# A change to a kernel

A Trainium2 kernel in Tile for eight cores. Each change is traced through the code before it is run; then its result is given, and at the end why.

## The inputs

From the reference program:

~~~python
kernel_name = 'mk_adaln_d1_jaxref_r8_3ce4e8'
_drawn_inputs = setup_float32
def setup_float32(seed: int=0):
    np.random.seed(seed)
    _w = jnp.asarray
    def _L0_attn_setup():
        import jax, jax.numpy as jnp
        import numpy as np
        B, S, D = (4, 256, 128)
        H = 16
        HD = D // H
        key = jax.random.key(0)
        ks = jax.random.split(key, 5)
        x = jax.random.normal(ks[0], (B, S, D), dtype=jnp.float32)
        w_qkv = jax.random.normal(ks[1], (3 * D, D), dtype=jnp.float32) * (1.0 / np.sqrt(D))
        b_qkv = jax.random.normal(ks[2], (3 * D,), dtype=jnp.float32) * 0.01
        w_out = jax.random.normal(ks[3], (D, D), dtype=jnp.float32) * (1.0 / np.sqrt(D))
        b_out = jax.random.normal(ks[4], (D,), dtype=jnp.float32) * 0.01
        return {'x': x, 'w_qkv': w_qkv, 'b_qkv': b_qkv, 'w_out': w_out, 'b_out': b_out}
    _L0_attn_in = _L0_attn_setup()
    def _L0_ffn_setup():
        import jax, jax.numpy as jnp
        import numpy as np
        import math
        DMODEL = 128
        DFF = 512
        NUM_EXPERTS = 8
        TOPK = 2
        CAP_FACTOR = 1.25
        EPS = 1.1920929e-07
        def _trunc_normal(key, shape, fan_in, scale=1.0):
            std = scale * (1.0 / fan_in) ** 0.5
            return jax.random.truncated_normal(key, -2.0, 2.0, shape, jnp.float32) * std
        key = jax.random.key(0)
        ks = jax.random.split(key, 5)
        return {'x': jax.random.normal(ks[0], (2, 256, DMODEL), jnp.float32), 'router_weight': _trunc_normal(ks[1], (NUM_EXPERTS, DMODEL), DMODEL), 'ff_pre_act_weight': _trunc_normal(ks[2], (NUM_EXPERTS, DFF, DMODEL), DMODEL), 'gate_weight': _trunc_normal(ks[3], (NUM_EXPERTS, DFF, DMODEL), DMODEL), 'ff_post_act_weight': _trunc_normal(ks[4], (NUM_EXPERTS, DMODEL, DFF), DFF)}
    _L0_ffn_in = _L0_ffn_setup()
    _L0_c = _w((lambda *s: np.random.randn(*s).astype(np.float32) * 0.05)(4, 128))
    _L0_wmod = _w((lambda *s: np.random.randn(*s).astype(np.float32) * 0.05)(128, 6 * 128) * 128 ** (-0.5))
    _d = {'L0_attn_x': _L0_attn_in['x'], 'L0_attn_w_qkv': _L0_attn_in['w_qkv'], 'L0_attn_b_qkv': _L0_attn_in['b_qkv'], 'L0_attn_w_out': _L0_attn_in['w_out'], 'L0_attn_b_out': _L0_attn_in['b_out'], 'L0_ffn_router_weight': _L0_ffn_in['router_weight'], 'L0_ffn_ff_pre_act_weight': _L0_ffn_in['ff_pre_act_weight'], 'L0_ffn_gate_weight': _L0_ffn_in['gate_weight'], 'L0_ffn_ff_post_act_weight': _L0_ffn_in['ff_post_act_weight'], 'L0_c': _L0_c, 'L0_wmod': _L0_wmod}
    _x0 = _d['L0_attn_x']
    _d['L0_attn_x'] = jax.random.normal(jax.random.fold_in(jax.random.key(0), 1), (4, 1024, 128), dtype=_x0.dtype)
    del _x0
    return _d
def setup_float32(seed=0):
    import zlib
    import numpy as np
    out = dict(_drawn_inputs(seed))
    spreads = {}
    factors = {'L0_attn_b_qkv': 8.0, 'L0_attn_b_out': 8.0}
    for name, (base, spread) in spreads.items():
        noise = np.random.default_rng([zlib.crc32(name.encode()), seed]).standard_normal(out[name].shape)
        drawn = base * np.exp(spread * noise) if base else spread * noise
        out[name] = jnp.asarray(drawn.astype(out[name].dtype))
    for name, factor in factors.items():
        out[name] = (out[name] * factor).astype(out[name].dtype)
    return out
def setup_inputs():
    return {k: jnp.asarray(v).astype(jnp.bfloat16) for k, v in setup_float32(0).items()}
~~~

## The kernel

This version passes the check below. Parts that the changes do not touch are left out, as marked.

~~~python
import contextlib
import numpy as np
import ml_dtypes
import concourse.bass as bass
import concourse.tile as tile
from concourse import mybir
from concourse.kernels.custom_comms.mesh import tile_mesh_allgather_device
F32 = mybir.dt.float32
BF = mybir.dt.bfloat16
ALU = mybir.AluOpType
ACTF = mybir.ActivationFunctionType
AX = mybir.AxisListType
GROUPS = [list(range(8))]
ALLC = ("core_a", "core_b", "hbm")
NEG = -1.0e30
CAP = 64
def input_shard_spec():
    return {
        "L0_attn_x": (("core_a", "core_b"), None, None),
        "L0_c": (("core_a", "core_b"), None),
        "L0_ffn_ff_pre_act_weight": (ALLC, None, None),
        "L0_ffn_gate_weight": (ALLC, None, None),
        "L0_ffn_ff_post_act_weight": (ALLC, None, None),
    }
def _consts():
    ident = np.eye(128, dtype=np.float32)
    tri = np.triu(np.ones((128, 128), np.float32), 1)
    iota = np.tile(np.arange(1, CAP + 1, dtype=np.float32)[None, :], (128, 1))
# ... lines 29 to 46 left out
def _slow_consts():
# ... lines 48 to 53 left out
    lower = np.tile(np.tril(np.ones((8, 8), np.float32), -1).reshape(1, 64), (128, 1))
# ... lines 55 to 67 left out
def kernel(tc, ins, outs):
# ... lines 69 to 88 left out
    wd_d = nc.dram_tensor("wscratch", [128, 8, 32], F32)
    with (
        contextlib.ExitStack() as stack,
        tc.tile_pool(name="const", bufs=1) as cp,
        tc.tile_pool(name="work", bufs=2) as wp,
        tc.tile_pool(name="small", bufs=3) as sp,
        tc.tile_pool(name="pp", bufs=4) as ppool,
        tc.tile_pool(name="psS", bufs=2, space=bass.MemoryType.PSUM) as psS,
        tc.tile_pool(name="psG", bufs=1, space=bass.MemoryType.PSUM) as psG,
        tc.tile_pool(name="psY", bufs=1, space=bass.MemoryType.PSUM) as psY,
        tc.tile_pool(name="psM", bufs=1, space=bass.MemoryType.PSUM) as psM,
    ):
        dum = cp.tile([128, 1], F32, name="dum")
        half = cp.tile([128, 1], F32, name="half")
        xt = cp.tile([128, 8, 128], BF, name="xt")
        xn = x_d[0].rearrange("(j t) d -> t j d", t=128)
        cc_ = cp.tile([128, 1], BF, name="ccol")
        wmod = cp.tile([128, 768], BF, name="wmod")
        cs0 = cp.tile([128, 144], BF, name="cs0")
        cs1 = cp.tile([128, 320], BF, name="cs1")
        ident, hm16 = cs0[:, 0:128], cs0[:, 128:144]
        tri, iota1, ones = cs1[:, 0:128], cs1[:, 128:192], cs1[:, 192:320]
        wq_n = cp.tile([128, 3, 128], BF, name="wq_n")
        bq = cp.tile([128, 4], BF, name="bq")
        cper = cp.tile([128, 256], BF, name="cper")
        perm, mk128 = cper[:, 0:128], cper[:, 128:256]
        we_n = cp.tile([128, 3, 512], BF, name="we_n")
        xv2 = x_d[0].rearrange("(m q t) d -> t q m d", t=2, q=128)
        xo = cp.tile([128, 4, 128], BF, name="xo")
        wo_n = cp.tile([128, 128], BF, name="wo_n")
        rw_n = cp.tile([8, 128], BF, name="rw_n")
        V = cp.tile([128, 8, 16, 9], BF, name="V")
        mine = [cp.tile([128, 128], BF, name=f"mine{i}") for i in range(4)]
        every = [cp.tile([128, 8, 128], BF, name=f"every{i}") for i in range(4)]
        wmine = cp.tile([128, 1536], BF, name="wmine")
        wall = cp.tile([128, 8, 1536], BF, name="wall")
        mhalf = half[:]
        ok = cp.tile([128, 4, 40], BF, name="ok")
        stat = cp.tile([128, 16], BF, name="stat")
        statall = cp.tile([128, 8, 16], BF, name="statall")
        flag = cp.tile([128, 1], mybir.dt.int32, name="flag")
        cc = stack.enter_context(tc.collective(replica_groups=GROUPS, shared_outs=[wall[:], statall[:]] + [t[:] for t in every], sems=6))
        wsem, gsem, *osem = cc.sems
        ET = mybir.EngineType
# ... lines 133 to 138 left out
        wz = cp.tile([128, 512], BF, name="wz")
        nc.vector.memset(wz[:], 0.0)
        def warm(k, n=512):
            wt = psS.tile([128, 2, 512], F32, name="warm", tag="S")
            for _ in range(k):
                nc.tensor.matmul(wt[:, 0, 0:n], lhsT=wz[:, 0:128], rhs=wz[:, 0:n], start=True, stop=True, skip_group_check=True)
# ... lines 145 to 169 left out
        st = cp.tile([128, 8, 6], F32, name="st1")
        mv = cp.tile([128, 8, 2], F32, name="mv1")
        rstd = cp.tile([128, 8], F32, name="rstd1")
        ve = cp.tile([128, 8], F32, name="ve1")
        xh = cp.tile([128, 8, 128], BF, name="xh")
        hT = cp.tile([128, 8, 128], BF, name="hT")
        QT = cp.tile([128, 512], BF, name="QT")
        KT = cp.tile([128, 1024], BF, name="KT")
        Qb = cp.tile([128, 4, 16, 128], BF, name="Qb")
        wT = cp.tile([128, 3, 128], BF, name="wT")
        mod = cp.tile([128, 8], F32, name="mod")
        oc = cp.tile([128, 2], F32, name="oc")
        qb = cp.tile([128, 2], F32, name="qb")
        gg = cp.tile([128, 2], F32, name="gg")
        hm = cp.tile([128, 16, 128], BF, name="hm_x")
        def gg_chain():
            sgn = sp.tile([128, 2], F32, name="sgn")
            gv = mod[:, 2:6:3]
            nc.vector.tensor_scalar(sgn[:], gv, 0.0, 2.0, ALU.is_ge, ALU.mult)
            nc.vector.tensor_scalar(sgn[:], sgn[:], -1.0, None, ALU.add)
            nc.vector.tensor_tensor(gg[:], gv, sgn[:], ALU.mult)
            nc.vector.scalar_tensor_tensor(gg[:], gg[:], 0.25, sgn[:], ALU.max, ALU.mult)
        def ln_stats(a, b):
            for j in range(a, b):
                nc.vector.bn_stats(st[:, j], xt[:, j])
            for j in range(a, b):
                nc.vector.bn_aggr(mv[:, j], st[:, j])
            nc.vector.tensor_scalar(ve[:, a:b], mv[:, a:b, 1], 1e-5, None, ALU.add)
            nc.gpsimd.tensor_tensor(rstd[:, a:b], ve[:, a:b], mhalf.to_broadcast([128, b - a]), ALU.pow)
        def ln_xh(a, b):
            for j in range(a, b):
                nc.vector.tensor_scalar(xh[:, j], xt[:, j], mv[:, j, 0:1], rstd[:, j : j + 1], ALU.subtract, ALU.mult)
        def perm_mm(tp, a, b):
            for j in range(a, b):
                nc.tensor.matmul(tp[:, (j - a) * 128 : (j - a + 1) * 128], lhsT=xh[:, j], rhs=perm, start=True, stop=True, skip_group_check=True)
        def q_mm(ps, i):
            nc.tensor.matmul(ps[:, 0:128], lhsT=wT[:, 0], rhs=hT[:, 2 * i : 2 * i + 2, 0:64], start=True, stop=True, skip_group_check=True)
        def qb_mul(eng, i, a, b):
            eng.tensor_tensor(Qb[:, i, a:b], QT[:, i * 128 : (i + 1) * 128].unsqueeze(1).to_broadcast([128, b - a, 128]), hm[:, a:b], ALU.mult)
        def v_evac(eng, ps, a, b):
            o, n = V[:, a:b, :, 0:8], ps.rearrange("p (j h e) -> p j h e", j=b - a, h=16)
            if eng is nc.scalar:
                eng.activation(o, n, ACTF.Copy)
            else:
                eng.tensor_copy(o, n)
        th = sp.tile([128, 1], F32, name="cth")
        nc.scalar.activation(th[:], cc_[:], ACTF.Tanh, scale=0.5)
        ln_stats(0, 2)
        th2 = sp.tile([128, 1], F32, name="cth2")
        nc.vector.tensor_scalar(th2[:], th[:], 0.5, 0.5, ALU.mult, ALU.add)
        sc = sp.tile([128, 1], BF, name="csil")
        nc.vector.tensor_tensor(sc[:], th2[:], cc_[:], ALU.mult)
        modp = psM.tile([128, 512], F32, name="m", tag="m")
        tpw = psG.tile([128, 1024], BF, name="tpw", tag="g")
# ... lines 224 to 237 left out
        Pd = [cp.tile([128, 2, 512], BF, name=f"Pd{n}") for n in range(4)]
        P0 = [cp.tile([128, 2, 512], BF, name=f"P0{n}") for n in range(3)]
        for t in P0:
            nc.gpsimd.memset(t[:, :, 0:64], 0.0)
            nc.gpsimd.memset(t[:, :, 256:320], 0.0)
        nc.gpsimd.memset(V[:, :, :, 8:9], 1.0)
        warm(1, 128)
        ps0 = psS.tile([128, 1024], F32, name="ps0", tag="S")
        ps1 = psS.tile([128, 1024], F32, name="ps1", tag="S")
        perm_mm(ps0, 0, 2)
        nc.scalar.activation(hT[:, 0:2].rearrange("p a b -> p (a b)"), ps0[:, 0:256], ACTF.Identity, bias=mod[:, 0:1], scale=oc[:, 0:1])
        nc.scalar.activation(hm[:, 8:12], hm16[:, 8:12].unsqueeze(2).to_broadcast([128, 4, 128]), ACTF.Copy)
        nc.tensor.matmul(ps1[:, 0:512], lhsT=wz[:, 0:128], rhs=wz[:], start=True, stop=True, skip_group_check=True)
        q_mm(ps1[:, 0:128], 0)
        nc.tensor.matmul(ps1[:, 512:768], lhsT=wT[:, 1], rhs=hT[:, 0:2].rearrange("p a b -> p (a b)"), start=True, stop=True, skip_group_check=True)
        for j in range(2):
            nc.tensor.matmul(ps0[:, 512 + j * 128 : 640 + j * 128], lhsT=hT[:, j], rhs=wT[:, 2], start=True, stop=True, skip_group_check=True)
        nc.scalar.activation(QT[:, 0:128], ps1[:, 0:128], ACTF.Identity, bias=qb[:, 0:1], scale=8.0 ** -0.5)
        nc.vector.tensor_scalar(KT[:, 0:256], ps1[:, 512:768], qb[:, 1:2], None, ALU.add)
        qb_mul(nc.vector, 0, 0, 4)
        nc.scalar.activation(hm[:, 12:16], hm16[:, 12:16].unsqueeze(2).to_broadcast([128, 4, 128]), ACTF.Copy)
        v_evac(nc.scalar, ps0[:, 512:768], 0, 2)
        for z in range(1, 4):
            qb_mul(nc.vector, 0, 4 * z, 4 * z + 4)
        ln_xh(2, 4)
        for t in Pd:
            nc.gpsimd.memset(t[:, :, 0:64], 0.0)
        woT = cp.tile([128, 136], BF, name="woT")
        rwT = woT[:, 128:136]
        dgs = cp.tile([128, 128], BF, name="dgs")
        gbb = cp.tile([128, 128], F32, name="gbb")
        rwo = cp.tile([128, 16], BF, name="rwo")
        cst = cp.tile([128, 8], F32, name="cst")
        def prep(a, b, tiles, late):
            n = b - a
            if late:
                ln_stats(a, b)
                yield 1, False, False
                ln_xh(a, b)
            ps = psG.tile([128, 512], F32, name="psx", tag="g")
            perm_mm(ps, a, b)
            o = hT[:, a:b].rearrange("p a b -> p (a b)")
            if late:
                yield 1, False, False
            nc.scalar.activation(o, ps[:, 0 : n * 128], ACTF.Identity, bias=mod[:, 0:1], scale=oc[:, 0:1])
            yield 1, False, False
            nt = len(tiles) * 128
            psv = psG.tile([128, 512], F32, name="psv", tag="p")
            psq = psv[:, 256:512]
            for t, i in enumerate(tiles):
                q_mm(psq[:, t * 128 : t * 128 + 128], i)
            nc.tensor.matmul(ps[:, 0 : n * 128], lhsT=wT[:, 1], rhs=o, start=True, stop=True, skip_group_check=True)
            for j in range(a, b):
                nc.tensor.matmul(psv[:, (j - a) * 128 : 128 + (j - a) * 128], lhsT=hT[:, j], rhs=wT[:, 2], start=True, stop=True, skip_group_check=True)
            yield 1, False, False
            q0 = tiles[0] * 128
            nc.scalar.activation(QT[:, q0 : q0 + nt], psq[:, 0:nt], ACTF.Identity, bias=qb[:, 0:1], scale=8.0 ** -0.5)
            nc.vector.tensor_scalar(KT[:, a * 128 : b * 128], ps[:, 0 : n * 128], qb[:, 1:2], None, ALU.add)
            v_evac(nc.scalar, psv[:, 0 : n * 128], a, b)
            if tiles[0] == 3:
                add(qb3(), 1)
            elif late:
                qb_mul(nc.vector, 2, 0, 4)
                qb_mul(nc.gpsimd, 2, 8, 12)
                yield 1, False, False
                qb_mul(nc.vector, 2, 4, 8)
                qb_mul(nc.gpsimd, 2, 12, 16)
                add(preps[3])
            else:
                for z in range(4):
                    qb_mul(nc.vector, tiles[0], 4 * z, 4 * z + 4)
                add(preps[2])
        def qb3():
            qb_mul(nc.gpsimd, 3, 0, 4)
            qb_mul(nc.vector, 3, 8, 12)
            yield 1, False, False
            qb_mul(nc.gpsimd, 3, 4, 8)
            yield 1, False, False
            qb_mul(nc.vector, 3, 12, 16)
            yield 1, False, False
        def misc_setup():
            wo_s = cp.tile([128, 128], BF, name="wo_s")
            nc.vector.tensor_scalar(wo_s[:], wo_n[:], gg[:, 0:1], None, ALU.mult)
            dg = cp.tile([128, 128], BF, name="dg")
            nc.vector.tensor_scalar(dg[:], ident, gg[:, 1:2], None, ALU.mult)
            bog = sp.tile([128, 2], F32, name="bog")
            nc.vector.tensor_tensor(bog[:, 0:1], bq[:, 3:4], gg[:, 0:1], ALU.mult)
            yield 1, True, False
            tp = psM.tile([128, 1024], BF, name="m", tag="m")
# ... lines 327 to 332 left out
            bcp = psM.tile([128, 512], F32, name="m", tag="m")
# ... lines 334 to 342 left out
        def weights():
            for m in range(3):
                yield 0, True, False
                tp = psM.tile([128, 1024], BF, name="m", tag="m")
                for c in range(4):
                    nc.tensor.transpose(tp[:, c * 128 : (c + 1) * 128], we_n[:, m, c * 128 : (c + 1) * 128], ident)
                yield 1, False, True
                nc.scalar.activation(wmine[:, m * 512 : (m + 1) * 512], tp[:, 0:512], ACTF.Copy)
            yield 1, False, False
            cc.remote_dma_broadcast_einops(wall[:], wmine[:], remote_sem=wsem, repeat="R p f -> S p R f")
            cc.wait_inc(wsem, 16, acquire=[wall[:]], expected_ns=9000)
            yield 1, False, False
# ... lines 355 to 403 left out
        def ydum(k):
            nc.tensor.matmul(ybank[:, 144 : 144 + k], lhsT=wz[:, 0:128], rhs=wz[:, 0:k], start=False, stop=True, skip_group_check=True)
        def emit_qk(u):
            i, pieces = u[0], u[1]
            S = psS.tile([128, 2, 512], F32, name="Sc", tag="S")
# ... lines 409 to 421 left out
        def emit_exp(u, S):
            pt = u[2]
            if pt is None:
                pt = ppool.tile([128, 2, 512], BF, name="Pf")
            nc.scalar.activation(u[3](pt), u[3](S), ACTF.Exp)
            return pt
        def emit_mask(u, pt):
            for (eng, sl, m_) in u[4]:
                eng.tensor_tensor(sl(pt), sl(pt), m_, ALU.mult)
        def emit_pv(u, pt, y, first):
            for (bk, col, h, j, qo, w) in u[1]:
                nc.tensor.matmul(
                    y[:, h, :], lhsT=pt[:, bk, col + w - 128 : col + w], rhs=V[:, j, h, :],
                    start=first, stop=True, skip_group_check=True,
                )
                first = False
        def post(i, y):
            def mt(dt=F32):
                if i == 3:
                    z = psS.tile([128, 1024 if dt == F32 else 2048], dt, name="mS", tag="S")
                    return z
                return psM.tile([128, 512 if dt == F32 else 1024], dt, name="m", tag="m")
            hold = i < 3
            wm = warm
            def ok_d():
                nc.gpsimd.tensor_scalar(ok[:, i, 0:16], rD[:], 1e-30, None, ALU.is_ge)
                nc.gpsimd.tensor_scalar(ok[:, i, 16:32], rD[:], 1e25, None, ALU.is_le)
            def ok_m():
                nc.gpsimd.tensor_scalar(ok[:, i, 32:40], pm[:], float(CAP), None, ALU.is_le)
                nc.gpsimd.tensor_tensor(stat[:, 0:8], stat[:, 0:8], M[:], ALU.add)
            if i == 3:
                rD = sp.tile([128, 16], F32, name="rD")
                nc.vector.reciprocal(rD[:], y[:, :, 8])
                yn = wp.tile([128, 16, 8], BF, name="yn")
# ... lines 456 to 462 left out
                yT = wp.tile([128, 128], BF, name="yT")
# ... lines 464 to 469 left out
                x1 = wp.tile([128, 128], F32, name="x1")
                nc.vector.tensor_tensor(x1[:], xo[:, i], po[:, 0:128], ALU.add)
                st2 = sp.tile([128, 6], F32, name="st2")
                nc.vector.bn_stats(st2[:], x1[:])
                mv2 = sp.tile([128, 2], F32, name="mv2")
                nc.vector.bn_aggr(mv2[:], st2[:])
                xc = wp.tile([128, 128], BF, name="xc")
                nc.vector.tensor_scalar(xc[:], x1[:], mv2[:, 0:1], None, ALU.subtract)
                ve2 = sp.tile([128, 1], F32, name="ve2")
                nc.vector.tensor_scalar(ve2[:], mv2[:, 1:2], 1e-5, None, ALU.add)
                rs = sp.tile([128, 1], F32, name="rs2")
# ... lines 481 to 485 left out
                xcT = wp.tile([128, 128], BF, name="xcT")
# ... lines 487 to 490 left out
                xh2 = wp.tile([128, 128], BF, name="xh2")
                lg = sp.tile([128, 8], F32, name="lg3")
                nc.vector.scalar_tensor_tensor(lg[:], pl[:, 0:8], rs[:], cst[:], ALU.mult, ALU.add)
                pl = lg
                m8 = sp.tile([128, 8], F32, name="m8")
                nc.vector.max(m8[:], pl[:, 0:8])
                M = sp.tile([128, 8], BF, name="M")
                nc.vector.tensor_scalar(M[:], pl[:, 0:8], m8[:, 1:2], None, ALU.is_ge)
                nh = sp.tile([128, 1], F32, name="nh")
                nc.vector.tensor_scalar(nh[:], m8[:, 1:2], -0.5, None, ALU.mult)
                E1 = sp.tile([128, 8], F32, name="E1")
# ... lines 502 to 508 left out
                T = sp.tile([128, 1], F32, name="T")
                nc.scalar.activation(T[:], m8[:, 0:1], ACTF.Tanh, bias=nh[:], scale=0.5)
                pm = sp.tile([128, 8], BF, name="pm")
                nc.vector.scalar_tensor_tensor(pm[:], pp[:, 0:8], 1.0, M[:], ALU.add, ALU.mult)
                ok_m()
                P = wp.tile([128, 8, CAP], BF, name="P")
# ... lines 515 to 518 left out
                w2 = sp.tile([128, 1], F32, name="w2")
                nc.vector.tensor_scalar(w2[:], T[:], -0.5, 0.5, ALU.mult, ALU.add)
                A = sp.tile([128, 8], F32, name="A")
                nc.vector.tensor_scalar(A[:], E1[:], T[:], w2[:], ALU.mult, ALU.add)
                W = sp.tile([128, 8], BF, name="W")
                nc.vector.tensor_tensor(W[:], A[:], M[:], ALU.mult)
                Pw = wp.tile([128, 8, CAP], BF, name="Pw")
                nc.gpsimd.tensor_tensor(Pw[:], P[:], W[:].unsqueeze(2).to_broadcast([128, 8, CAP]), ALU.mult)
                hG = wp.tile([128, 8, CAP], BF, name="hG")
# ... lines 528 to 532 left out
                PT = wp.tile([128, 4, 128], BF, name="PT")
                def pw_t():
                    tp = psY.tile([128, 1024], BF, name="y")
                    for kk in range(4):
                        nc.tensor.transpose(tp[:, kk * 128 : (kk + 1) * 128], Pw[:, 2 * kk : 2 * kk + 2].rearrange("p a b -> p (a b)"), ident)
                    return tp
                yield 1, False, False
            else:
                rD = sp.tile([128, 16], F32, name="rD")
                nc.vector.reciprocal(rD[:], y[:, :, 8])
                yn = wp.tile([128, 16, 8], BF, name="yn")
# ... lines 544 to 550 left out
                yT = wp.tile([128, 128], BF, name="yT")
# ... lines 552 to 556 left out
                x1 = wp.tile([128, 128], F32, name="x1")
                nc.vector.tensor_tensor(x1[:], xo[:, i], po[:, 0:128], ALU.add)
                st2 = sp.tile([128, 6], F32, name="st2")
                nc.vector.bn_stats(st2[:], x1[:])
                mv2 = sp.tile([128, 2], F32, name="mv2")
                nc.vector.bn_aggr(mv2[:], st2[:])
                ve2 = sp.tile([128, 1], F32, name="ve2")
                nc.vector.tensor_scalar(ve2[:], mv2[:, 1:2], 1e-5, None, ALU.add)
                rs = sp.tile([128, 1], F32, name="rs2")
                nc.gpsimd.tensor_tensor(rs[:], ve2[:], mhalf, ALU.pow)
                yield 1, hold, False
                xh2 = wp.tile([128, 128], BF, name="xh2")
# ... lines 569 to 572 left out
                h2T = wp.tile([128, 128], BF, name="h2T")
                nc.vector.tensor_scalar(h2T[:], tp[:, 0:128], oc[:, 1:2], mod[:, 3:4], ALU.mult, ALU.add)
                pl = mt()
                nc.tensor.matmul(pl[:, 0:8], lhsT=h2T[:], rhs=rwT, start=True, stop=True)
                yield 1, False, hold
                m8 = sp.tile([128, 8], F32, name="m8")
                nc.vector.max(m8[:], pl[:, 0:8])
                M = sp.tile([128, 8], BF, name="M")
                nc.vector.tensor_scalar(M[:], pl[:, 0:8], m8[:, 1:2], None, ALU.is_ge)
                nh = sp.tile([128, 1], F32, name="nh")
                nc.vector.tensor_scalar(nh[:], m8[:, 1:2], -0.5, None, ALU.mult)
                E1 = sp.tile([128, 8], F32, name="E1")
                nc.vector.tensor_scalar(E1[:], pl[:, 0:8], m8[:, 0:1], None, ALU.is_equal)
                pp = mt()
                nc.tensor.matmul(pp[:, 0:8], lhsT=tri, rhs=M[:], start=True, stop=True)
                yield 1, False, hold
                T = sp.tile([128, 1], F32, name="T")
                nc.scalar.activation(T[:], m8[:, 0:1], ACTF.Tanh, bias=nh[:], scale=0.5)
                pm = sp.tile([128, 8], BF, name="pm")
                nc.vector.scalar_tensor_tensor(pm[:], pp[:, 0:8], 1.0, M[:], ALU.add, ALU.mult)
                P = wp.tile([128, 8, CAP], BF, name="P")
                nc.vector.tensor_tensor(P[:], pm[:].unsqueeze(2).to_broadcast([128, 8, CAP]), iota1.unsqueeze(1).to_broadcast([128, 8, CAP]), ALU.is_equal)
                pg = mt()
                nc.tensor.matmul(pg[:, 0:512], lhsT=xh2[:], rhs=P[:].rearrange("p a b -> p (a b)"), start=True, stop=True)
                w2 = sp.tile([128, 1], F32, name="w2")
                nc.vector.tensor_scalar(w2[:], T[:], -0.5, 0.5, ALU.mult, ALU.add)
                A = sp.tile([128, 8], F32, name="A")
                nc.vector.tensor_scalar(A[:], E1[:], T[:], w2[:], ALU.mult, ALU.add)
                W = sp.tile([128, 8], BF, name="W")
                nc.vector.tensor_tensor(W[:], A[:], M[:], ALU.mult)
                Pw = wp.tile([128, 8, CAP], BF, name="Pw")
                nc.gpsimd.tensor_tensor(Pw[:], P[:], W[:].unsqueeze(2).to_broadcast([128, 8, CAP]), ALU.mult)
                yield 1, False, hold
                hG = wp.tile([128, 8, CAP], BF, name="hG")
                nc.scalar.activation(hG[:].rearrange("p a b -> p (a b)"), pg[:, 0:512], ACTF.Identity, bias=mod[:, 3:4], scale=oc[:, 1:2])
                tp = mt(BF)
                for kk in range(4):
                    nc.tensor.transpose(tp[:, kk * 128 : (kk + 1) * 128], Pw[:, 2 * kk : 2 * kk + 2].rearrange("p a b -> p (a b)"), ident)
                yield 1, False, hold
                PT = wp.tile([128, 4, 128], BF, name="PT")
                nc.vector.tensor_copy(PT[:].rearrange("p a b -> p (a b)"), tp[:, 0:512])
# ... lines 614 to 619 left out
            def gp_mm(k):
                if i == 3 and k == 2:
                    g_ = psG.tile([128, 512], F32, name="gg_", tag="g")
                    p_ = psG.tile([128, 512], F32, name="gp_", tag="p")
                    gps[k] = (g_[:], p_[:])
                elif i == 3:
                    gt = psS.tile([128, 2, 512], F32, name="gt", tag="S")
                    gps[k] = (gt[:, 0], gt[:, 1])
                else:
                    g_ = psM.tile([128, 512], F32, name="m", tag="m") if k % 2 else psG.tile([128, 512], F32, name="gg_", tag="g")
                    p_ = psG.tile([128, 512], F32, name="gp_", tag="p")
                    gps[k] = (g_[:], p_[:])
                for m in (0, 1):
                    for e in range(2):
                        for c in range(4):
                            o = (c * 2 + e) * CAP
                            nc.tensor.matmul(
                                gps[k][m][:, o : o + CAP],
                                lhsT=wall[:, 2 * k + e, m * 512 + c * 128 : m * 512 + (c + 1) * 128],
                                rhs=hG[:, 2 * k + e], start=True, stop=True, skip_group_check=True,
                            )
            def silu(k):
                t = wp.tile([128, 512], BF, name="tanh")
                a = wp.tile([128, 4, 2, CAP], BF, name=f"a{k}")
                acts.append(a)
                if tail[0]:
                    if i == 2:
                        v = wp.tile([128, 512], BF, name="v")
                        nc.scalar.activation(v[:], gps[k][1], ACTF.Copy)
                        nc.scalar.activation(t[:], gps[k][0], ACTF.Silu)
                        ts[k] = (t, v, None)
                        return
                    nc.scalar.activation(t[:], gps[k][0], ACTF.Silu)
                    nc.vector.tensor_tensor(a[:].rearrange("p a b c -> p (a b c)"), gps[k][1], t[:], ALU.mult)
                    return
                v = wp.tile([128, 512], BF, name="v")
                nc.vector.tensor_scalar(v[:], gps[k][1], 0.5, None, ALU.mult)
                nc.scalar.activation(t[:], gps[k][0], ACTF.Tanh, scale=0.5)
                ts[k] = (t, v)
            def glu(k):
                if k not in ts:
                    return
                t, v = ts[k][:2]
                if len(ts[k]) == 3:
                    nc.vector.tensor_tensor(acts[k][:].rearrange("p a b c -> p (a b c)"), v[:], t[:], ALU.mult)
                    return
                u = wp.tile([128, 512], BF, name="u")
                nc.vector.scalar_tensor_tensor(u[:], t[:], 1.0, gps[k][0], ALU.add, ALU.mult)
                eng = nc.vector if k == 3 else nc.gpsimd
                eng.tensor_tensor(acts[k][:].rearrange("p a b c -> p (a b c)"), v[:], u[:], ALU.mult)
            def pe_mm(k):
                for e in range(2):
                    for c in range(4):
                        nc.tensor.matmul(
                            pe[64 * e : 64 * e + 64, k], lhsT=acts[k][:, c, e],
                            rhs=wall[:, 2 * k + e, 1024 + c * 128 : 1024 + (c + 1) * 128],
                            start=(k == (2 if i == 3 and k >= 2 else 0) and c == 0), stop=(c == 3), skip_group_check=True,
                        )
            gp_mm(0)
            if i == 3:
                gp_mm(1)
                eo = wp.tile([128, 4, 128], BF, name="eo")
                def fin(k, pb):
                    nc.vector.tensor_tensor(eo[:, k : k + 2], pb, gbb[:].unsqueeze(1).to_broadcast([128, 2, 128]), ALU.mult)
                def fin_mm(k):
                    for kk in (k, k + 1):
                        nc.tensor.matmul(pf[:, 0:128], lhsT=PT[:, kk], rhs=eo[:, kk], start=(kk == 0), stop=(kk == 3))
                v4 = lambda t: t.rearrange("p (a b) -> p a b", a=4)
                silu(0)
# ... lines 689 to 693 left out
                pe_t = psM.tile([128, 512], F32, name="m", tag="m")
# ... lines 695 to 697 left out
                silu(3)
                nc.vector.tensor_copy(PT[:].rearrange("p a b -> p (a b)"), pwt[:, 0:512])
                yield 1, False, False
                pf = psY.tile([128, 512], F32, name="y")[:]
                pe_2 = psS.tile([128, 2, 512], F32, name="pe2", tag="S")
# ... lines 703 to 708 left out
                fin_mm(2)
                nc.vector.tensor_tensor(mine[i][:], pf[:, 0:128], x1[:], ALU.add)
            else:
                ffn[0] += 1
                yield 1, False, hold
                for k in range(4):
                    if tail[0] and k:
                        silu(k)
                        yield 1, False, hold
                        glu(k - 1)
                        if k < 3:
                            gp_mm(k + 1)
                            silu(k + 1)
                        yield 1, False, hold
                        if k == 1:
                            glu(1)
                            yield 1, False, hold
                            gp_mm(3)
                            glu(2)
                            silu(3)
                            yield 1, False, hold
                        elif k == 2:
                            glu(2)
                            yield 1, False, hold
                        break
                    if k:
                        glu(k - 1)
                    silu(k)
                    if k < 3:
                        gp_mm(k + 1)
                    yield 1, False, hold
                pe_t = psG.tile([128, 512], F32, name="pe", tag="p")
                pe = pe_t[:].rearrange("p (a b) -> p a b", a=4)
# ... lines 742 to 748 left out
            if i < 3:
                if not tail[0]:
                    yield 1, False, False
                eo = wp.tile([128, 4, 128], BF, name="eo")
                nc.scalar.activation(eo[:], pe, ACTF.Copy)
                yield 1, False, False
                if tail[0]:
                    pf = psY.tile([128, 512], F32, name="y")[:]
                else:
                    pf = psG.tile([128, 512], F32, name="pf", tag="g")[:]
                for k in range(4):
                    nc.tensor.matmul(pf[:, 0:128], lhsT=PT[:, k], rhs=eo[:, k], start=(k == 0), stop=(k == 3))
                fg = wp.tile([128, 128], F32, name="fg")
                if tail[0]:
                    pfs = wp.tile([128, 128], F32, name="pfs")
                    nc.scalar.activation(pfs[:], pf[:, 0:128], ACTF.Copy)
                    yield 1, False, False
                    nc.gpsimd.tensor_tensor(fg[:], pfs[:], gbb[:], ALU.mult)
                    nc.gpsimd.tensor_tensor(mine[i][:], x1[:], fg[:], ALU.add)
                else:
                    yield 1, False, False
                    nc.vector.tensor_tensor(fg[:], pf[:, 0:128], gbb[:], ALU.mult)
                    nc.vector.tensor_tensor(mine[i][:], x1[:], fg[:], ALU.add)
                    yield 1, False, False
            cc.remote_dma_broadcast_einops(every[i][:], mine[i][:], remote_sem=osem[i], repeat="R p f -> S p R f")
            cc.wait_inc(osem[i], 16, acquire=[every[i][:]], expected_ns=3000)
            nc.sync.dma_start(out=ov[i], in_=every[i][:].rearrange("p (b h) d -> p b (h d)", h=2))
            yield 1, False, False
        lanes = []
        tail = [False]
        clock = [0]
        mlock = [None]
        def run_lanes(final=False):
            for ln in list(lanes):
                while ln in lanes and (final or ln["t"] <= clock[0]):
                    if ln["m"] and mlock[0] not in (None, ln["g"]):
                        break
                    try:
                        gap, need, hold_m = next(ln["g"])
                        if hold_m:
                            mlock[0] = ln["g"]
                        elif mlock[0] is ln["g"]:
                            mlock[0] = None
                        ln["t"], ln["m"] = clock[0] + gap, need
                    except StopIteration:
                        lanes.remove(ln)
                        if mlock[0] is ln["g"]:
                            mlock[0] = None
        def add(g, delay=0, first=False):
            lanes.insert(0 if first else len(lanes), {"g": g, "t": clock[0] + delay, "m": False})
        def drain(g):
            while any(ln["g"] is g for ln in lanes):
                run_lanes()
                clock[0] += 1
        preps = {1: prep(2, 4, [1], False), 2: prep(4, 6, [2], True), 3: prep(6, 8, [3], True)}
# ... lines 804 to 808 left out
        N = len(units)
        S = emit_qk(units[0])
        y = None
        pts = {}
        def pv(n):
            nonlocal y, ybank
            i = units[n][0]
            first = n == 0 or units[n - 1][0] != i
            if first:
                ybank = psY.tile([128, 512], F32, name="y")
                y = ybank[:, 0:144].rearrange("p (a b) -> p a b", b=9)
            emit_pv(units[n], pts.pop(n), y, first)
            if n + 1 == N or units[n + 1][0] != i:
                add(post(i, y), delay=i // 3, first=i == 2)
        for n, u in enumerate(units):
# ... lines 824 to 838 left out
            S = Sn
# ... lines 840 to 844 left out
        gt = psS.tile([128, 2, 512], F32, name="gsum", tag="S")
        nc.tensor.matmul(gt[:, 0, 0:128], lhsT=ones, rhs=statall[:].rearrange("p a b -> p (a b)"), start=True, stop=True)
        tot = sp.tile([128, 16], F32, name="tot")
        nc.vector.reduce_sum(tot[:], gt[:, 0, 0:128].rearrange("p (r s) -> p s r", s=16), axis=AX.X)
        tok = sp.tile([128, 12], F32, name="tok")
# ... lines 850 to 858 left out
        def slow():
            with tc.tile_pool(name="slow", bufs=1) as lp, tc.tile_pool(name="slow2", bufs=1) as l2:
                pid2 = nc.sync.partition_id()
                smask = lp.tile([128, 4, 1024], BF, name="smask")
                nc.sync.dma_start(out=smask[:].rearrange("p a b -> p (a b)"), in_=smask_d[bass.ds(pid2 % 2, 1)].squeeze(0))
                myidx = lp.tile([128, 4], F32, name="myidx")
                nc.sync.dma_start(out=myidx[:], in_=idx_d[bass.ds(pid2, 1)].squeeze(0))
                lower = lp.tile([128, 64], F32, name="lower")
                nc.sync.dma_start(out=lower[:], in_=lower_d[:, :])
                order = lp.tile([128, 4096], F32, name="order")
                nc.sync.dma_start(out=order[:], in_=order_d[0:1, :].to_broadcast([128, 4096]))
                yall = lp.tile([128, 64, 9], F32, name="yall")
                x1s = lp.tile([128, 4, 128], F32, name="x1s")
                h2s = lp.tile([128, 4, 128], BF, name="h2s")
                wts = lp.tile([128, 4, 8], F32, name="wts")
                wrk = lp.tile([128, 8, 4], F32, name="wrk")
                Qf = Qb[:].rearrange("p i h q -> p (i h) q")
                with tc.For_i(0, 64, 1) as n:
                    qn = l2.tile([128, 128], BF, name="qn")
                    nc.vector.tensor_copy(qn[:].unsqueeze(1), Qf[:, bass.ds(n, 1), :])
                    vn = l2.tile([128, 8, 9], BF, name="vn")
                    nc.vector.tensor_copy(vn[:].unsqueeze(2), V[:, :, bass.ds(n % 16, 1), :])
                    S = psS.tile([128, 2, 512], F32, name="Sl", tag="S")
                    for j in range(8):
                        nc.tensor.matmul(S[:, j // 4, (j % 4) * 128 : (j % 4 + 1) * 128], lhsT=qn[:], rhs=KT[:, j * 128 : (j + 1) * 128], start=True, stop=True, skip_group_check=True)
                    Sm = l2.tile([128, 1024], F32, name="Sm", tag="b4")
                    nc.vector.tensor_tensor(Sm[:].unsqueeze(1), S[:].rearrange("p a b -> p (a b)").unsqueeze(1), smask[:, bass.ds(n // 16, 1), :], ALU.add)
                    mx = l2.tile([128, 1], F32, name="mx")
                    nc.vector.reduce_max(mx[:], Sm[:], axis=AX.X)
                    nc.vector.tensor_scalar(Sm[:], Sm[:], mx[:], None, ALU.subtract)
                    Pb = l2.tile([128, 1024], BF, name="Pb", tag="b2")
                    nc.scalar.activation(Pb[:], Sm[:], ACTF.Exp)
                    tp = psG.tile([128, 1024], BF, name="tpl", tag="g")
                    for j in range(8):
                        nc.tensor.transpose(tp[:, j * 128 : (j + 1) * 128], Pb[:, j * 128 : (j + 1) * 128], ident)
                    Pt = l2.tile([128, 1024], BF, name="Pt")
                    nc.vector.tensor_copy(Pt[:], tp[:])
                    yp = psM.tile([128, 512], F32, name="m", tag="m")
# ... lines 897 to 899 left out
                with tc.For_i(0, 4, 1) as i:
                    yi = l2.tile([128, 16, 9], F32, name="yi")
                    nc.vector.tensor_copy(yi[:].unsqueeze(1), yall[:].rearrange("p (i h) e -> p i h e", i=4)[:, bass.ds(i, 1)])
                    rD = l2.tile([128, 16], F32, name="rDl")
                    nc.vector.reciprocal(rD[:], yi[:, :, 8])
                    yn = l2.tile([128, 16, 8], BF, name="ynl")
                    nc.vector.tensor_tensor(yn[:], yi[:, :, 0:8], rD[:].unsqueeze(2).to_broadcast([128, 16, 8]), ALU.mult)
                    tp = psG.tile([128, 1024], BF, name="tpl", tag="g")
                    nc.tensor.transpose(tp[:, 0:128], yn[:].rearrange("p a b -> p (a b)"), ident)
                    yT = l2.tile([128, 128], BF, name="yTl")
                    nc.vector.tensor_copy(yT[:], tp[:, 0:128])
                    po = psM.tile([128, 512], F32, name="m", tag="m")
                    nc.tensor.matmul(po[:, 0:128], lhsT=ones, rhs=dgs[:], start=True, stop=False)
                    nc.tensor.matmul(po[:, 0:128], lhsT=yT[:], rhs=woT[:, 0:128], start=False, stop=True)
                    xi = l2.tile([128, 128], F32, name="xi")
                    nc.vector.tensor_tensor(xi[:].unsqueeze(1), xo[:, bass.ds(i, 1), :], po[:, 0:128].unsqueeze(1), ALU.add)
                    nc.vector.tensor_copy(x1s[:, bass.ds(i, 1), :], xi[:].unsqueeze(1))
                    st2 = l2.tile([128, 6], F32, name="st2l")
                    nc.vector.bn_stats(st2[:], xi[:])
                    mv2 = l2.tile([128, 2], F32, name="mv2l")
                    nc.vector.bn_aggr(mv2[:], st2[:])
                    ve2 = l2.tile([128, 1], F32, name="ve2l")
                    nc.vector.tensor_scalar(ve2[:], mv2[:, 1:2], 1e-5, None, ALU.add)
                    rs = l2.tile([128, 1], F32, name="rs2l")
                    nc.gpsimd.tensor_tensor(rs[:], ve2[:], mhalf, ALU.pow)
                    xh2 = l2.tile([128, 128], BF, name="xh2l")
                    nc.vector.tensor_scalar(xh2[:], xi[:], mv2[:, 0:1], rs[:], ALU.subtract, ALU.mult)
                    tp2 = psG.tile([128, 1024], BF, name="tpl", tag="g")
                    nc.tensor.transpose(tp2[:, 0:128], xh2[:], ident)
                    hi = l2.tile([128, 128], BF, name="hi")
                    nc.vector.tensor_scalar(hi[:], tp2[:, 0:128], oc[:, 1:2], mod[:, 3:4], ALU.mult, ALU.add)
                    nc.vector.tensor_copy(h2s[:, bass.ds(i, 1), :], hi[:].unsqueeze(1))
                    pl = psM.tile([128, 512], F32, name="m", tag="m")
                    nc.tensor.matmul(pl[:, 0:8], lhsT=hi[:], rhs=rwT, start=True, stop=True)
                    lg = l2.tile([128, 8], F32, name="lg")
                    nc.vector.tensor_copy(lg[:], pl[:, 0:8])
                    G = l2.tile([128, 8, 8], F32, name="Gt")
                    Q = l2.tile([128, 8, 8], F32, name="Qt")
# ... lines 938 to 943 left out
                    sel = l2.tile([128, 8], F32, name="sel")
                    nc.vector.reduce_sum(sel[:], G[:], axis=AX.X)
                    nc.vector.tensor_scalar(sel[:], sel[:], 2.0, None, ALU.is_lt)
                    mx = l2.tile([128, 1], F32, name="mxr")
                    nc.vector.reduce_max(mx[:], lg[:], axis=AX.X)
                    nc.vector.tensor_scalar(lg[:], lg[:], mx[:], None, ALU.subtract)
                    ex = l2.tile([128, 8], F32, name="exl")
                    nc.scalar.activation(ex[:], lg[:], ACTF.Exp)
                    nc.vector.tensor_tensor(ex[:], ex[:], sel[:], ALU.mult)
                    sm = l2.tile([128, 1], F32, name="smr")
# ... lines 954 to 959 left out
                wev = lp.tile([128, 8, 32], F32, name="wev")
                tile_mesh_allgather_device(tc, wev[:], wrk[:].rearrange("p a b -> p (a b)"), "R p f -> S p R f", replica_groups=GROUPS)
                wv = lp.tile([128, 8, 8, 4], F32, name="wv")
                nc.vector.tensor_copy(wv[:], wev[:].rearrange("p r (e i) -> p e r i", e=8))
                nc.sync.dma_start(out=wd_d[:, :, :], in_=wv[:].rearrange("p e r i -> p e (r i)"))
                kwT = lp.tile([128, 8, 4], F32, name="kwT")
                with tc.For_i(0, 8, 1) as e:
                    wb = lp.tile([128, 128, 32], F32, name="wb")
                    nc.sync.dma_start(out=wb[:].unsqueeze(2), in_=wd_d[:, bass.ds(e, 1), :].unsqueeze(0).to_broadcast([128, 128, 1, 32]))
                    wbf = wb[:].rearrange("p a b -> p (a b)")
                    wc = l2.tile([128, 4], F32, name="wc")
                    nc.vector.tensor_copy(wc[:].unsqueeze(1), wrk[:, bass.ds(e, 1), :])
                    rk = l2.tile([128, 4], F32, name="rk")
                    for i in range(4):
                        gb_ = lp.tile([128, 4096], BF, name="cgb", tag="big")
# ... lines 975 to 979 left out
                kw = lp.tile([128, 4, 8], F32, name="kw")
                nc.vector.tensor_tensor(kw[:], kwT[:].rearrange("p e i -> p i e"), wts[:], ALU.mult)
                ks = lp.tile([128, 4], F32, name="ks")
# ... lines 983 to 986 left out
                acc = lp.tile([128, 4, 128], F32, name="accl")
                nc.vector.memset(acc[:], 0.0)
                with tc.For_i(0, 32, 1) as n:
                    i_, e_ = bass.ds(n // 8, 1), bass.ds(n % 8, 1)
                    wn = l2.tile([128, 2048], BF, name="wn", tag="b4")
                    nc.vector.tensor_copy(wn[:, 0:1536].unsqueeze(1), wall[:, e_, :])
                    hn = l2.tile([128, 128], BF, name="hn")
                    nc.vector.tensor_copy(hn[:].unsqueeze(1), h2s[:, i_, :])
                    kn = l2.tile([128, 1], F32, name="kn")
                    nc.vector.tensor_copy(kn[:].unsqueeze(1), kw[:].rearrange("p i e -> p (i e)")[:, bass.ds(n, 1)].unsqueeze(2))
                    g_ = psG.tile([128, 512], F32, name="gg_", tag="g")
                    p_ = psG.tile([128, 512], F32, name="gp_", tag="p")
# ... lines 999 to 1001 left out
                    t = l2.tile([128, 512], F32, name="tl", tag="b2")
# ... lines 1003 to 1005 left out
                    a = l2.tile([128, 512], BF, name="al")
                    nc.vector.tensor_tensor(a[:], t[:], p_[:], ALU.mult)
                    po = psM.tile([128, 512], F32, name="m", tag="m")
# ... lines 1009 to 1012 left out
                mine_s = lp.tile([128, 4, 128], BF, name="mine_s")
                nc.vector.tensor_tensor(mine_s[:], acc[:], x1s[:], ALU.add)
                es = lp.tile([128, 4096], BF, name="cgb", tag="big")[:].rearrange("p (r f) -> p r f", r=8)
# ... lines 1016 to 1023 left out
~~~

## The check

Each version is built for the chip and then run in the instruction-level simulator with its race detector on. The run must end, and the outputs must be finite and agree with the reference within bounds. A version can fail by a data race, a semaphore race, a deadlock, NaN or inf, wrong values, a read of memory that it has not written, or a refusal by the build. The simulator fills memory that was never written with NaN and refuses most reads of bytes that still belong to an earlier tile. Tile gives a tile its slot at its first write; tiles of one tag take their slots in the order in which the code first writes them, while other ready work may be reordered; a deadlock over slots is found when the kernel is built.

## Change 1, to the kernel above

~~~diff
--- before.py
+++ after.py
@@ -271,9 +271,13 @@
         def prep(a, b, tiles, late):
             n = b - a
             if late:
-                ln_stats(a, b)
-                yield 1, False, False
-                ln_xh(a, b)
+                if a == 4:
+                    ln_stats(4, 8)
+                    yield 1, False, False
+                    ln_xh(a, b)
+                else:
+                    ln_xh(a, b)
+                    yield 1, False, False
             ps = psG.tile([128, 512], F32, name="psx", tag="g")
             perm_mm(ps, a, b)
             o = hT[:, a:b].rearrange("p a b -> p (a b)")
@@ -605,12 +609,8 @@
                 yield 1, False, hold
                 hG = wp.tile([128, 8, CAP], BF, name="hG")
                 nc.scalar.activation(hG[:].rearrange("p a b -> p (a b)"), pg[:, 0:512], ACTF.Identity, bias=mod[:, 3:4], scale=oc[:, 1:2])
-                tp = mt(BF)
-                for kk in range(4):
-                    nc.tensor.transpose(tp[:, kk * 128 : (kk + 1) * 128], Pw[:, 2 * kk : 2 * kk + 2].rearrange("p a b -> p (a b)"), ident)
                 yield 1, False, hold
                 PT = wp.tile([128, 4, 128], BF, name="PT")
-                nc.vector.tensor_copy(PT[:].rearrange("p a b -> p (a b)"), tp[:, 0:512])
             if i < 3:
                 ok_d()
                 ok_m()
@@ -675,6 +675,8 @@
                             rhs=wall[:, 2 * k + e, 1024 + c * 128 : 1024 + (c + 1) * 128],
                             start=(k == (2 if i == 3 and k >= 2 else 0) and c == 0), stop=(c == 3), skip_group_check=True,
                         )
+            while any(ln["g"] in preps.values() for ln in lanes):
+                yield 1, False, hold
             gp_mm(0)
             if i == 3:
                 gp_mm(1)
@@ -710,7 +712,11 @@
                 nc.vector.tensor_tensor(mine[i][:], pf[:, 0:128], x1[:], ALU.add)
             else:
                 ffn[0] += 1
+                tp = mt(BF)
+                for kk in range(4):
+                    nc.tensor.transpose(tp[:, kk * 128 : (kk + 1) * 128], Pw[:, 2 * kk : 2 * kk + 2].rearrange("p a b -> p (a b)"), ident)
                 yield 1, False, hold
+                nc.vector.tensor_copy(PT[:].rearrange("p a b -> p (a b)"), tp[:, 0:512])
                 for k in range(4):
                     if tail[0] and k:
                         silu(k)
@@ -748,7 +754,7 @@
                 ffn[0] -= 1
             if i < 3:
                 if not tail[0]:
-                    yield 1, False, False
+                    yield 2, False, False
                 eo = wp.tile([128, 4, 128], BF, name="eo")
                 nc.scalar.activation(eo[:], pe, ACTF.Copy)
                 yield 1, False, False
@@ -759,17 +765,15 @@
                 for k in range(4):
                     nc.tensor.matmul(pf[:, 0:128], lhsT=PT[:, k], rhs=eo[:, k], start=(k == 0), stop=(k == 3))
                 fg = wp.tile([128, 128], F32, name="fg")
+                pfs = wp.tile([128, 128], F32, name="pfs")
                 if tail[0]:
-                    pfs = wp.tile([128, 128], F32, name="pfs")
                     nc.scalar.activation(pfs[:], pf[:, 0:128], ACTF.Copy)
                     yield 1, False, False
-                    nc.gpsimd.tensor_tensor(fg[:], pfs[:], gbb[:], ALU.mult)
-                    nc.gpsimd.tensor_tensor(mine[i][:], x1[:], fg[:], ALU.add)
                 else:
                     yield 1, False, False
-                    nc.vector.tensor_tensor(fg[:], pf[:, 0:128], gbb[:], ALU.mult)
-                    nc.vector.tensor_tensor(mine[i][:], x1[:], fg[:], ALU.add)
-                    yield 1, False, False
+                    nc.scalar.activation(pfs[:], pf[:, 0:128], ACTF.Copy)
+                nc.gpsimd.tensor_tensor(fg[:], pfs[:], gbb[:], ALU.mult)
+                nc.gpsimd.tensor_tensor(mine[i][:], x1[:], fg[:], ALU.add)
             cc.remote_dma_broadcast_einops(every[i][:], mine[i][:], remote_sem=osem[i], repeat="R p f -> S p R f")
             cc.wait_inc(osem[i], 16, acquire=[every[i][:]], expected_ns=3000)
             nc.sync.dma_start(out=ov[i], in_=every[i][:].rearrange("p (b h) d -> p b (h d)", h=2))
~~~

### Trace

1. The diff in its order:
   - `prep`, late branch: for `a == 4` it runs `ln_stats(4, 8)`, yields, then `ln_xh(4, 6)`. For `a == 6` it runs `ln_xh(6, 8)`, then yields. Touches `st`, `mv`, `ve`, `rstd`, `xh`.
   - `post`, i<3: the four transposes of `Pw` into `tp = mt(BF)` (psM tag "m") and the copy into `PT` leave their old place. `PT` is still created there.
   - New loop before `gp_mm(0)`: yields with `hold` while any prep is in `lanes`.
   - The transposes return after `gp_mm(0)`, and the copy to `PT` follows the next yield.
   - The gap before `eo` becomes 2 when not in the tail.
   - `pfs` is now used on both paths. ScalarE evacuates `pf`, GpSimd does the multiply and add, and one yield is gone.

2. Statistics for blocks 6 and 7. The question is whether `ln_xh(6, 8)` can read `mv` or `rstd` before anything writes them. `preps[3]` is inserted only by `add(preps[3])`, near the end of `prep(4, 6, [2], True)`, after that generator ran `ln_stats(4, 8)`. The loop there covers j = 4, 5, 6, 7. `ve[:, 4:8]` is [128,4], and `mhalf.to_broadcast([128, b - a])` is [128,4] too. All operands are SBUF, so GpSimd may do it. Writers precede readers in the code, and Tile tracks the dependency. The loads of `xt` are in left-out lines; `st`, `mv`, `ve` and `rstd` all have eight columns. Every byte read has a writer.

3. Yield counts in the late prep. For a=6, before: stats, yield, xh+perm, yield, activation. After: xh, yield, perm, yield, activation. For a=4 the count is unchanged. "psx" (tag "g") and "psv" (tag "p") keep their first-write order and clock offsets.

4. Can the new loop spin for ever? `while any(ln["g"] in preps.values() for ln in lanes)` yields `1, False, hold`. With `final` false, `ln["t"]` becomes clock+1, so the lane leaves the inner `while` and the others run. Post 0 may hold `mlock` meanwhile. Preps yield only `1, False, False`, so `ln["m"]` is False and the lock never stops them. They therefore advance and reach `StopIteration`. Between `preps[2]` and `preps[3]` no gap opens, because the second is added before the first is removed. `qb3()` is not one of the dictionary's values and does not extend the wait.

5. With `final=True` the inner loop would not leave the post lane while a prep remained. The last prep makes `QT`, `KT` and `V` for tile 3, and the last units consume those. If it were still in `lanes` at the end, those units would have been emitted without their operands. The loop over units is partly left out, but on the printed dependency the preps are over by then, so the test is False for posts 2 and 3.

6. Who else needs the lock during the wait? `weights()` asks with `yield 0, True, False`, and `misc_setup` asks too. Post 0 uses `rwT` before this point and `wall` right after it. The new wait adds time only after the spot where post 0 already held the lock for its logits, rank and `pg` stages. A weights lane shut out here would already have been shut out at those earlier held yields. `gp_mm(0)` is only emitted later than before, so `wall` is no less written.

7. Tag "m" (one slot) through the moved block. Before: `pg`, then `tp`, then `gp_mm(1)`'s `g_`. Now `pg` is read by the `hG` activation; `gp_mm(0)` takes psG "g" and "p" since `k % 2` is 0; then `tp` takes "m". A yield with `hold` keeps other lockers out. Then `nc.vector.tensor_copy(PT...)` reads `tp`, and k=0 runs `silu(0)` and `gp_mm(1)`, whose `g_` takes "m" after that copy. The order is pg, tp, g_1, g_3, each reader emitted before the next first write of the same post. Post 3 writes `pe_t` in "m" without asking for the lock. If that falls between `tp` and its copy, `pe_t` waits for a VectorE copy that depends only on the earlier transposes. For tag "m" alone that makes a wait but no cycle.

8. Names and late readers. `tp` and `PT` are locals of `post`, and the i<3 branch sets both before the copy. `PT` gets its slot at the copy, and `pf` reads it later. `Pw` lives longer: tag "Pw" has two slots, and its writer comes after the first stages that need the lock. Posts 0 to 2 do not run their FFN stages together, since the holder keeps `mlock` until `pe_mm(1)` has been emitted. A third `Pw` therefore comes after the first one's transposes. The transposes write BF from BF with `ident` BF, as at the old place, and fill 512 of 1024 columns; the copy reads `tp[:, 0:512]`.

9. Tags "g" and "p" between prep and FFN. Could post 0's `gps[0]` be live when a prep first-writes "psx"? The new loop removes that interleaving: `gp_mm(0)` comes after all preps are gone. This reduces slot waits.

10. The gap of 2 before `eo`. Here `pe` sits in "p" one clock longer with the lock released. The next post must first pass its own projection, layer norm, logits, rank and `pg` stages, each behind a yield, before its `gp_mm(0)` writes "p". Were it to come sooner, its write would wait for `nc.scalar.activation(eo[:], pe, ...)`. At that distance nothing closes a cycle.

11. If `tail[0]` flips during these yields, `pf` is either psY or psG, and both later branches emit the copy `pfs <- pf[:, 0:128]`. No path leaves `pfs` unwritten.

12. The new ending. ScalarE reads `pf` from PSUM into F32 `pfs`. GpSimd then takes `pfs`, `gbb`, `x1` and `fg`, all cp or wp SBUF tiles, so the PSUM page of the Trainium skill, which bars GpSimd from PSUM, is kept. `gbb` comes from `misc_setup`, partly left out; the old code read it too. The arithmetic is unchanged: x1 + pf·gbb, rounded once into `mine[i]`. The SBUF page says GpSimd and VectorE share a port pair as an exclusive lock, which costs time only.

13. The broadcast after the removed yield. `remote_dma_broadcast_einops(every[i][:], mine[i][:], remote_sem=osem[i], ...)` reads `mine[i]` after the GpSimd add in code order, so Tile makes it wait. `wait_inc(osem[i], 16, ...)` uses one semaphore per i. Total clocks are 2+1+1 against 1+1+1+1, so the send is emitted at the same tick.

14. Delay carried to later posts. Post 0 may finish a few units later, and post 2 is inserted first in `lanes`, so it could win the lock before post 1. Buffers `mine`, `every`, `osem` and `ok[:, i]` are indexed by i, and `stat` is a sum. If post 1 runs in the tail, `silu` takes its direct product and `glu` returns on `k not in ts`. The order may change without changing the result, as long as posts 0 to 2 have made their writes to `ok` and `stat` before post 3 uses them.

15. Weighing. No uncovered read, illegal operand or slot cycle was found. The riskiest new access is the late `tp` in the single "m" slot, closed by the `PT` copy emitted before `gp_mm(1)` under the held lock. The remaining risk is tail interleaving with post 3 through left-out lines. The version is expected to pass.

Verdict before the run: it passes the check (chance of passing: 79 in 100).

### Result

The version passed the check.

## Why change 1 passed

A near version deadlocked:

~~~text
concourse.bass_interp.DeadlockException: Deadlock detected!
Tile gg__745 (needed by I-747, InstMatmult from kernel.py::633) is waiting for a slot of tag 'g' of pool 'psG' (bufs=1); all of that tag's slots are held by psx_697.
If the tiles on a line above must be live at the same time, raise bufs= for their tag or give some of them another tag.
Core 0, ins I-748, InstMatmult from kernel.py::633 deadlocked waiting for instruction I-747, InstMatmult from kernel.py::633 to start in instruction I-748
Core 0, ins I-749, InstMatmult from kernel.py::633 deadlocked waiting for instruction I-748, InstMatmult from kernel.py::633 to start in instruction I-749
[cut]
~~~

From that version to this one:

~~~diff
--- before.py
+++ after.py
@@ -272,8 +272,11 @@
             n = b - a
             if late:
-                ln_stats(a, b)
-                yield 1, False, False
-                ln_xh(a, b)
-                yield 1, False, False
+                if a == 4:
+                    ln_stats(4, 8)
+                    yield 1, False, False
+                    ln_xh(a, b)
+                else:
+                    ln_xh(a, b)
+                    yield 1, False, False
             ps = psG.tile([128, 512], F32, name="psx", tag="g")
             perm_mm(ps, a, b)
@@ -673,4 +676,6 @@
                             start=(k == (2 if i == 3 and k >= 2 else 0) and c == 0), stop=(c == 3), skip_group_check=True,
                         )
+            while any(ln["g"] in preps.values() for ln in lanes):
+                yield 1, False, hold
             gp_mm(0)
             if i == 3:
~~~

The easiest place to break is the single slot of psG tag "g". `prep` holds "psx" there over several yields: `perm_mm` writes it, an activation reads it into `hT`, the K matmul (`lhsT=wT[:, 1]`) writes it again, and the `KT` add reads it last. For posts 0 to 2, `gp_mm(0)` takes its `g_` from the same tag.

If `gp_mm(0)` is emitted between `perm_mm` and the K matmul, its matmul stands in front of the K matmul in TensorE's program order. It waits for a release that the K matmul must precede. The near version shows this: "gg__745", needed by I-747, waits for tag "g" held by "psx_697", and I-748 and I-749 stand behind I-747. That the blocked access to "psx" is the K matmul's write is likely; the message does not name it.

Its late `prep` had one more yield per call, so the lane ran longer, and nothing held `gp_mm(0)` back. Here `while any(ln["g"] in preps.values() for ln in lanes)` lets `gp_mm(0)` out only when no prep lane is left. Each `preps` successor is added before its predecessor ends, so no gap opens. The removed yield alone, without the loop, was not run. In the kernel before the change, which passes, only emission timing kept the two apart.

The rule comes from the code (`bufs=1`, in-order matmuls) and the message.

On a chip. No chip run of this version is shown, and a pass in the simulator leaves that open.

The trace in hindsight. Steps 4 and 9 decided it: preps advance whatever the lock, and `gp_mm(0)` comes after all preps are gone. Step 9 asked about the mirror order, a prep first-writing "psx" while `gps[0]` is live, and counted the gain as fewer slot waits; the near run shows the other order, "psx" live when `g_` is wanted, and a deadlock. The last step ranked the "m" slot as riskiest instead.



The result settles, for this schedule, the doubts over the loop ending (steps 4 and 5) and post 3's use of "m" (step 7). Step 5 rested on the partly left-out unit loop, step 2 on left-out loads of `xt`, and step 8 partly on the left-out end of the FFN.

To carry over. When a generator's yields change and it keeps a one-slot PSUM tile across them, check which other lane can emit a first write of that tag before the tile's last matmul and reader. Look for a line that excludes this, because a delay count holds only for one timing.
